# Attention pass: input prefetch depth and placement of the first layer norm and the key projection within a step

A Trainium2 kernel in raw Bass, reviewed for correctness before it was run.

## The reference

~~~python
import numpy as np
import jax
import jax.numpy as jnp
def _softmax(x, axis=-1):
    return jax.nn.softmax(x, axis=axis)
def _gelu(x):
    return jax.nn.gelu(x, approximate=True)
def _silu(x):
    return jax.nn.silu(x)
def _sigmoid(x):
    return jax.nn.sigmoid(x)
def _layernorm(x, axis=-1, eps=1e-05):
    m = jnp.mean(x, axis=axis, keepdims=True)
    v = jnp.var(x, axis=axis, keepdims=True)
    return (x - m) / jnp.sqrt(v + eps)
def _scatter_add(tgt, idx, src, axis=0):
    return tgt.at[idx].add(src)
def _segment_sum(src, seg, n):
    return jax.ops.segment_sum(src, seg, n)
kernel_name = 'mk_flamingo_gated_d1_seqx_r4_9a58f6'
def setup_inputs(seed: int=0):
    np.random.seed(seed)
    _w = jnp.asarray
    def _rec_inputs():
        import jax
        import jax.numpy as jnp
        _rk = jax.random.key(seed)
        x = -0.0002928 + 1 * jax.random.normal(jax.random.fold_in(_rk, 1), (32, 256, 256), jnp.float32)
        _lenS = 256 - jax.random.randint(jax.random.fold_in(_rk, 7), (32,), 0, max(1, 256 // 4) + 1, jnp.int32)
        _lenS2 = 256 - jax.random.randint(jax.random.fold_in(_rk, 8), (32,), 0, max(1, 256 // 4) + 1, jnp.int32)
        _ctx_1024P = jax.random.normal(jax.random.fold_in(_rk, 11), (32, 16, 256), jnp.float32)
        _ctx_1024c = jax.random.dirichlet(jax.random.fold_in(_rk, 511), 0.3 * jnp.ones((16,), jnp.float32), (32, 256))
        _ctx_1024t = jnp.einsum('bsk,bkd->bsd', _ctx_1024c, _ctx_1024P)
        _ctx_1024t = _ctx_1024t * jax.lax.rsqrt(jnp.mean(jnp.square(_ctx_1024t)) + 1e-12) * 0.953939
        ctx_1024 = -1.39393e-06 + 0.999914 * (_ctx_1024t + 0.3 * jax.random.normal(jax.random.fold_in(_rk, 611), (32, 256, 256), jnp.float32))
        _g = jax.random.normal(jax.random.fold_in(_rk, 9001), (2, 1), jnp.float32)
        _g = jnp.sign(_g) * jnp.maximum(jnp.abs(_g), 1.0) + (_g == 0) * 1.0
        g_xattn = _g[0]
        g_ffn = _g[1]
        return (x, ctx_1024, g_xattn, g_ffn)
    x, ctx_1024, g_xattn, g_ffn = _rec_inputs()
    def _L0_xattn_setup():
        import jax, jax.numpy as jnp
        import numpy as np
        EMBED_DIM = 256
        NUM_HEADS = 16
        HEAD_DIM = EMBED_DIM // NUM_HEADS
        def _split_heads(x, B, S):
            return x.reshape(B, S, NUM_HEADS, HEAD_DIM).transpose(0, 2, 1, 3)
        key = jax.random.key(seed)
        ks = jax.random.split(key, 11)
        B, S, D = (2, 512, EMBED_DIM)
        scale = 1.0 / np.sqrt(D)
        inp = {'query': jax.random.normal(ks[0], (B, S, D), jnp.float32), 'key': jax.random.normal(ks[1], (B, S, D), jnp.float32), 'value': jax.random.normal(ks[2], (B, S, D), jnp.float32), 'Wq': jax.random.normal(ks[3], (D, D), jnp.float32) * scale, 'bq': jnp.zeros((D,), jnp.float32), 'Wk': jax.random.normal(ks[4], (D, D), jnp.float32) * scale, 'bk': jnp.zeros((D,), jnp.float32), 'Wv': jax.random.normal(ks[5], (D, D), jnp.float32) * scale, 'bv': jnp.zeros((D,), jnp.float32), 'Wo': jax.random.normal(ks[6], (D, D), jnp.float32) * scale, 'bo': jnp.zeros((D,), jnp.float32)}
        return inp
    _L0_xattn_all = _L0_xattn_setup()
    _L0_xattn_in = {k: v for k, v in _L0_xattn_all.items() if k in ('Wq', 'bq', 'Wk', 'bk', 'Wv', 'bv', 'Wo', 'bo')}
    del _L0_xattn_all
    def _L0_ffn_setup():
        import jax, jax.numpy as jnp
        import numpy as np
        E = 8
        K = 2
        CF = 1.25
        key = jax.random.key(seed)
        kx, kr, kg, ku, kd = jax.random.split(key, 5)
        D, F = (256, 1024)
        x = jax.random.normal(kx, (4, 512, D), dtype=jnp.float32)
        router_w = 0.02 * jax.random.normal(kr, (E, D), dtype=jnp.float32)
        wg = jax.random.normal(kg, (E, D, F), dtype=jnp.float32) / np.sqrt(D)
        wu = jax.random.normal(ku, (E, D, F), dtype=jnp.float32) / np.sqrt(D)
        wd = jax.random.normal(kd, (E, F, D), dtype=jnp.float32) / np.sqrt(F)
        return {'x': x, 'router_w': router_w, 'wg': wg, 'wu': wu, 'wd': wd}
    _L0_ffn_all = _L0_ffn_setup()
    _L0_ffn_in = {k: v for k, v in _L0_ffn_all.items() if k in ('router_w', 'wg', 'wu', 'wd')}
    del _L0_ffn_all
    return {'x': x, 'ctx_1024': ctx_1024, 'g_xattn': g_xattn, 'g_ffn': g_ffn, 'L0_xattn_Wq': _L0_xattn_in['Wq'], 'L0_xattn_bq': _L0_xattn_in['bq'], 'L0_xattn_Wk': _L0_xattn_in['Wk'], 'L0_xattn_bk': _L0_xattn_in['bk'], 'L0_xattn_Wv': _L0_xattn_in['Wv'], 'L0_xattn_bv': _L0_xattn_in['bv'], 'L0_xattn_Wo': _L0_xattn_in['Wo'], 'L0_xattn_bo': _L0_xattn_in['bo'], 'L0_ffn_router_w': _L0_ffn_in['router_w'], 'L0_ffn_wg': _L0_ffn_in['wg'], 'L0_ffn_wu': _L0_ffn_in['wu'], 'L0_ffn_wd': _L0_ffn_in['wd']}
def reference(x, ctx_1024, g_xattn, g_ffn, L0_xattn_Wq, L0_xattn_bq, L0_xattn_Wk, L0_xattn_bk, L0_xattn_Wv, L0_xattn_bv, L0_xattn_Wo, L0_xattn_bo, L0_ffn_router_w, L0_ffn_wg, L0_ffn_wu, L0_ffn_wd):
    import jax
    import jax.numpy as jnp
    def _L0_xattn_ref(query, key, value, Wq, bq, Wk, bk, Wv, bv, Wo, bo):
        import jax, jax.numpy as jnp
        import numpy as np
        EMBED_DIM = 256
        NUM_HEADS = 16
        HEAD_DIM = EMBED_DIM // NUM_HEADS
        def _split_heads(x, B, S):
            return x.reshape(B, S, NUM_HEADS, HEAD_DIM).transpose(0, 2, 1, 3)
        B, S, D = query.shape
        q = _split_heads(query @ Wq + bq, B, S)
        k = _split_heads(key @ Wk + bk, B, S)
        v = _split_heads(value @ Wv + bv, B, S)
        score = jnp.einsum('bhqd,bhkd->bhqk', q, k) / np.sqrt(HEAD_DIM)
        weights = jax.nn.softmax(score, axis=-1)
        attn = jnp.einsum('bhqk,bhkd->bhqd', weights, v)
        out = attn.transpose(0, 2, 1, 3).reshape(B, S, D)
        return out @ Wo + bo
    def _L0_ffn_ref(x, router_w, wg, wu, wd):
        import jax, jax.numpy as jnp
        import numpy as np
        E = 8
        K = 2
        CF = 1.25
        B, L, D = x.shape
        xf = x.reshape(-1, D)
        N = xf.shape[0]
        capacity = max(1, int(CF * N / E))
        logits = xf @ router_w.T
        probs = jax.nn.softmax(logits, axis=-1)
        topw, topi = jax.lax.top_k(probs, K)
        topw = topw / (topw.sum(-1, keepdims=True) + 1e-06)
        fe = topi.reshape(-1)
        fw = topw.reshape(-1)
        ft = jnp.repeat(jnp.arange(N), K)
        order = jnp.lexsort((-fw, fe))
        se, sw, st = (fe[order], fw[order], ft[order])
        counts = jax.ops.segment_sum(jnp.ones_like(se), se, num_segments=E)
        starts = jnp.cumsum(counts) - counts
        rank = jnp.arange(N * K) - starts[se]
        keep = rank < capacity
        pos = jnp.where(keep, rank, capacity)
        disp = jnp.zeros((E, capacity + 1, D), x.dtype).at[se, pos].set(xf[st])
        disp = disp[:, :capacity]
        g = jnp.einsum('ecd,edf->ecf', disp, wg)
        u = jnp.einsum('ecd,edf->ecf', disp, wu)
        eo = jnp.einsum('ecf,efd->ecd', jax.nn.silu(g) * u, wd)
        gathered = eo[se, jnp.minimum(pos, capacity - 1)]
        contrib = gathered * (sw * keep.astype(x.dtype))[:, None]
        out = jnp.zeros_like(xf).at[st].add(contrib)
        return out.reshape(B, L, D)
    x = x + jnp.tanh(g_xattn[0]) * _L0_xattn_ref(_layernorm(x, axis=-1), ctx_1024, ctx_1024, L0_xattn_Wq, L0_xattn_bq, L0_xattn_Wk, L0_xattn_bk, L0_xattn_Wv, L0_xattn_bv, L0_xattn_Wo, L0_xattn_bo)
    x = x + jnp.tanh(g_ffn[0]) * _L0_ffn_ref(_layernorm(x, axis=-1), L0_ffn_router_w, L0_ffn_wg, L0_ffn_wu, L0_ffn_wd)
    return x
_drawn_inputs = setup_inputs
def setup_inputs(seed=0):
    import zlib
    import numpy as np
    out = dict(_drawn_inputs(seed))
    spreads = {'L0_xattn_bq': (0.0, 0.1),
     'L0_xattn_bk': (0.0, 0.1),
     'L0_xattn_bv': (0.0, 0.1),
     'L0_xattn_bo': (0.0, 0.1)}
    factors = {}
    for name, (base, spread) in spreads.items():
        noise = np.random.default_rng([zlib.crc32(name.encode()), seed]).standard_normal(out[name].shape)
        drawn = base * np.exp(spread * noise) if base else spread * noise
        out[name] = jnp.asarray(drawn.astype(out[name].dtype))
    for name, factor in factors.items():
        out[name] = (out[name] * factor).astype(out[name].dtype)
    return out
~~~

## The kernel before

This version passed the check below.

Parts that the change does not touch are left out, as marked.

~~~python
from contextlib import ExitStack
import concourse.bass as bass
from concourse import mybir
P = 128
F32 = mybir.dt.float32
F16 = mybir.dt.float16
I32 = mybir.dt.int32
U32 = mybir.dt.uint32
ALU = mybir.AluOpType
ACT = mybir.ActivationFunctionType
AX_X = mybir.AxisListType.X
B, S, D = 32, 256, 256
H, HD = 16, 16
N = B * S
E, F = 8, 1024
K = 2
CAP = int(1.25 * N / E)
T = N // P
TC = S // P
KC = D // P
HM = H // KC
FC = F // P
EPS = 1e-5
QK_SCALE = 16.0
M_SCALE = QK_SCALE * QK_SCALE
SM_SCALE = 1.0 / HD ** 0.5
KROWS = 96
MROW = KROWS
ROW = D + E
SPARE = P
SLOTS = CAP // P
KEPT = 100.0
PRO, TRIPS, NBUF = 6, 8, 3
LAG_B, LAG_C, LAG_D = 1, 2, 4
STEPS = B + LAG_D + 1
T_USES = (0, 0, LAG_D)
P_USES = (0, 0, LAG_D, LAG_B)
M_USES = (LAG_B + 1, LAG_D + 1, LAG_B)
# ... lines 39 to 46 left out
def run(eng, step):
    for i in range(PRO):
        step(i, i % NBUF, i // NBUF)
    with eng.Fori(0, TRIPS) as trip:
        for r in range(NBUF):
            step(trip * NBUF + (PRO + r), r, trip + PRO // NBUF)
    for i in range(PRO + TRIPS * NBUF, STEPS):
        step(i, i % NBUF, i // NBUF)
def lagged(r, turn, lag):
    q = (r - lag) // NBUF
    return (r - lag) % NBUF, turn + q
def wide(ap, n):
    return ap.unsqueeze(1).to_broadcast([ap.shape[0], n, ap.shape[1]])
def attention(nc, dram, wsel, ident, raw):
    x, ctx, out, rows, rsum, rinv = (dram[k] for k in ("x", "ctx", "out", "rows", "rsum", "rinv"))
    NPT = 4
    with ExitStack() as es:
        def sb(name, shape, dt=F32):
            return es.enter_context(nc.sbuf_tensor(name, shape, dt))
        def pb(name):
            return es.enter_context(nc.psum_tensor(name, [P, 512], F32))
        def sem(name):
            return es.enter_context(nc.semaphore(name))
# ... lines 70 to 88 left out
        mhalf = sb("mhalf", [P, TC])
        xt = sb("xt", [P, NBUF, TC, D])
        ct = sb("ct", [P, NBUF, TC, D])
        st1 = sb("st1", [P, TC, 6])
        mv1 = sb("mv1", [P, TC, 2])
# ... lines 94 to 96 left out
        zT = sb("zT", [P, KC, S])
        cT = sb("cT", [P, NBUF, KC, S])
        q32 = sb("q32", [P, KC, S])
        k32 = sb("k32", [P, KC, S])
# ... lines 101 to 103 left out
        kl = sb("kl", [P, KC, S], F16)
        qa = [sb(f"qa{n}", [P, HM, KC, S], F16) for n in range(NBUF)]
        ka = [sb(f"ka{n}", [P, HM, KC, S], F16) for n in range(NBUF)]
        va = sb("va", [P, NBUF, TC, H, 2 * HD])
        mx = sb("mx", [P, TC, H])
        mrow = sb("mrow", [HM, KC, S], F16)
# ... lines 110 to 112 left out
        rec = sb("rec", [P, H * S // P])
        uc = sb("uc", [P, NBUF, KC, S])
        rb = sb("rb", [P, NBUF, KC, S])
        xr = sb("xr", [P, TC, D])
        xb = sb("xb", [P, TC, D])
# ... lines 118 to 147 left out
        waited = sem("waited")
        fixed = [sem(f"fixed{n}") for n in range(NBUF)]
        raw_in0 = sem("raw_in0")
        router_tp = sem("router_tp")
        t_mm, t_out = sem("t_mm"), sem("t_out")
        p_mm, p_out = sem("p_mm"), sem("p_out")
        m_mm, m_out = sem("m_mm"), sem("m_out")
        x_in = [sem(f"x_in{n}") for n in range(NBUF)]
        c_in = [sem(f"c_in{n}") for n in range(NBUF)]
        st1_done = sem("st1_done")
        mv1_done = sem("mv1_done")
        ve1_done = sem("ve1_done")
        rs1_done = sem("rs1_done")
        z_done = sem("z_done")
        qh_done = sem("qh_done")
        kh_done = sem("kh_done")
# ... lines 164 to 202 left out
        wt_done = sem("wt_done")
        wsel_done = sem("wsel_done")
        rows_out = sem("rows_out")
        N_CONST = 16 * (3 + H + 1 + 2 * KC + 3)
        POOL_CONSTS = 6
        FIXED = 5
        DVE_CONSTS = 6
        def token_rows(t, b, width):
            return t[bass.ts(b, TC), :, 0:width].rearrange("c p n -> p c n")
        block = es.enter_context(nc.Block())
        def alone(eng):
            eng.sem_inc(waited, 1)
        @block.sync
        def _(sp):
            for dst, src in ((wq_raw, dram["wq"]), (wk_raw, dram["wk"]), (wv_sb, dram["wv"])):
                sp.dma_start(dst[:], src.rearrange("(c p) n -> p c n", p=P)).then_inc(const_in, 16)
            for s in range(H):
                c, g, j = s // 8, (s // 4) % 2, s % 4
                p0 = 32 * j + HD * g
                sp.dma_start(wo_sb[p0:p0 + HD, c, :], dram["wo"][s * HD:(s + 1) * HD, :]).then_inc(const_in, 16)
            sp.dma_start(rt_rows[:], dram["router"]).then_inc(const_in, 16)
            with nc.allow_non_contiguous_dma(reason="256 bias values onto partitions, once"):
                for dst, src in ((bq_raw, dram["bq"]), (bk_raw, dram["bk"])):
                    for a in range(KC):
                        sp.dma_start(dst[:, a:a + 1], src[a * P:(a + 1) * P].rearrange("(m d) -> d m", m=HM)
                                     .unsqueeze(2)).then_inc(const_in, 16)
            for dst, src in ((bv_sb, dram["bv"]), (bo_sb, dram["bo"]), (g_raw, dram["g_xattn"])):
                sp.dma_start(dst[:], src.partition_broadcast(P)).then_inc(const_in, 16)
            sp.dma_start(xt[:, 0, :, :], token_rows(x, 0, D)).then_inc(x_in[0], 16)
            sp.dma_start(ct[:, 0, :, :], token_rows(ctx, 0, D)).then_inc(c_in[0], 16)
            def step(i, r, turn):
                if active(i, -1):
                    if due(i - 1):
                        sp.wait_ge(z_done, i - 1)
                    alone(sp)
                    sp.dma_start(xt[:, (r + 1) % NBUF, :, :], token_rows(x, i + 1, D)).then_inc(x_in[(r + 1) % NBUF], 16)
                    if due(i - 1):
                        sp.wait_ge(t_mm, uses(i - 2, T_USES, 1) + 1)
                    alone(sp)
                    sp.dma_start(ct[:, (r + 1) % NBUF, :, :], token_rows(ctx, i + 1, D)).then_inc(c_in[(r + 1) % NBUF], 16)
                if active(i, LAG_C + 1):
                    b = i - LAG_C - 1
                    rr, _ = lagged(r, turn, LAG_C + 1)
                    sp.wait_ge(u_done, 2 * b + 2)
                    for g in range(2):
                        sp.dma_start(rsum.rearrange("(j a c q) -> a j c q", j=4, a=2, c=KC)[g],
                                     u[HD:P:32, g:4:2, :]).then_inc(den_out, 16)
                    if due(b - 2):
                        sp.wait_ge(an_done, b - 2)
                    for g in range(2):
                        for j in range(4):
                            p0 = 32 * j + HD * g
                            sp.dma_start(uc[p0:p0 + HD, rr, :, :], u[32 * j:32 * j + HD, g:4:2, :]).then_inc(uc_in, 16)
                    sp.wait_ge(den_out, 32 * (b + 1))
                    if due(b):
                        sp.wait_ge(rec_done, b)
                    alone(sp)
                    sp.dma_start(den[:], rsum.rearrange("(p n) -> p n", p=P)).then_inc(den_in, 16)
                if active(i, LAG_B + 1):
                    b = i - LAG_B - 1
                    rr, _ = lagged(r, turn, LAG_B + 1)
                    sp.wait_ge(m_out, uses(i, M_USES, 0) + 1)
                    alone(sp)
                    sp.dma_start(qa[rr][MROW:MROW + 1, :, 1, :], mrow[:, 1, :]).then_inc(m_stack[1], 16)
                if active(i, LAG_D - 1):
                    b = i - LAG_D + 1
                    if due(b):
                        sp.wait_ge(xb_done, b)
                    alone(sp)
                    sp.dma_start(xr[:], token_rows(x, b, D)).then_inc(xr_in, 16)
                if active(i, 0):
                    sp.wait_ge(qh_done, i + 1)
                    alone(sp)
                    if isinstance(i, int) and i < NBUF:
                        sp.wait_ge(fixed[i], FIXED)
                    if due(i - 2):
                        sp.wait_ge(k_sc, H * (i - 2))
                    alone(sp)
                    sp.dma_start(qa[r][0:HD, :, :, :], qh[:]).then_inc(q_stack, 16)
                    sp.dma_start(qa[r][2 * HD:3 * HD, :, :, :], qh[:]).then_inc(q_stack, 16)
                    sp.wait_ge(ql_done, i + 1)
                    alone(sp)
                    sp.dma_start(qa[r][HD:2 * HD, :, :, :], ql[:]).then_inc(q_stack, 16)
                if active(i, 0):
                    sp.wait_ge(kh_done, i + 1)
                    alone(sp)
                    sp.dma_start(ka[r][0:HD, :, :, :], kh[:]).then_inc(k_stack, 16)
                    sp.dma_start(ka[r][HD:2 * HD, :, :, :], kh[:]).then_inc(k_stack, 16)
                    sp.wait_ge(kl_done, i + 1)
                    alone(sp)
                    sp.dma_start(ka[r][2 * HD:3 * HD, :, :, :], kl[:]).then_inc(k_stack, 16)
                if active(i, LAG_D + 1):
                    b = i - LAG_D - 1
                    sp.wait_ge(wt_done, b + 1)
                    alone(sp)
                    sp.dma_start(token_rows(rows, b, ROW), zr[:]).then_inc(rows_out, 16)
                if active(i, LAG_D):
                    b = i - LAG_D
                    sp.wait_ge(x1_done, b + 1)
                    alone(sp)
                    sp.dma_start(token_rows(out, b, D), x1[:]).then_inc(x1_out, 16)
                if active(i, LAG_B):
                    rr, _ = lagged(r, turn, LAG_B)
                    sp.wait_ge(m_out, uses(i, M_USES, 2) + 1)
                    alone(sp)
                    sp.dma_start(qa[rr][MROW:MROW + 1, :, 0, :], mrow[:, 0, :]).then_inc(m_stack[0], 16)
                if active(i, LAG_C + 1):
                    b = i - LAG_C - 1
                    rr, _ = lagged(r, turn, LAG_C + 1)
                    sp.wait_ge(rec_done, b + 1)
                    alone(sp)
                    if due(b):
                        sp.wait_ge(rb_in, 16 * b)
                    alone(sp)
                    sp.dma_start(rinv.rearrange("(p n) -> p n", p=P), rec[:]).then_inc(rec_out, 16)
                    sp.wait_ge(rec_out, 16 * (b + 1))
                    alone(sp)
                    sp.dma_start(rb[:, rr, :, :], rinv.rearrange("(j n) -> j n", j=8).unsqueeze(1)
                                 .to_broadcast([8, HD, KC * S])).then_inc(rb_in, 16)
            run(sp, step)
            for n in range(PREP):
                load_weights(sp, dram, raw, 0, n, raw_in0)
            sp.wait_ge(raw_in0, 48)
            sp.wait_ge(x1_out, 16 * B)
            sp.wait_ge(rows_out, 16 * B)
        @block.gpsimd
        def _(pool):
            nc.gpsimd.memset(ident[:], 0.0).then_inc(const_pool, 1)
            pool.wait_ge(const_pool, 1)
            nc.gpsimd.affine_select(out=ident[:], in_=ident[:], compare_op=ALU.not_equal, fill=1.0, base=0,
                                    pattern=[[-1, P]], channel_multiplier=1).then_inc(const_pool, 1)
            nc.gpsimd.iota(iota_e[:], [[1, E]], base=0, channel_multiplier=0,
                           allow_small_or_imprecise_dtypes=True).then_inc(const_pool, 1)
            nc.gpsimd.memset(eps_sb[:], EPS).then_inc(const_pool, 1)
            nc.gpsimd.memset(mhalf[:], -0.5).then_inc(const_pool, 1)
            nc.gpsimd.memset(va[:, :, :, :, HD:2 * HD], 1.0).then_inc(const_pool, 1)
            pool.wait_ge(const_pool, POOL_CONSTS)
            pool.wait_ge(const_dve, DVE_CONSTS)
            def row_scales(b):
                pool.wait_ge(mv1_done, b + 1)
                if due(b):
                    pool.wait_ge(z_done, b)
                nc.gpsimd.tensor_tensor(ve1[:], mv1[:, :, 1], eps_sb[:], ALU.add).then_inc(ve1_done, 1)
                pool.wait_ge(ve1_done, b + 1)
                nc.gpsimd.tensor_tensor(rs1[:], ve1[:], mhalf[:], ALU.pow).then_inc(rs1_done, 1)
            row_scales(0)
            def fixed_rows(n):
                pool.wait_ge(rs1_done, n + 1)
                count = 0
                for t, row0, row1, value in ((qa[n], 32, 64, 0.0), (ka[n], 32, 64, 0.0), (qa[n], 64, 96, 0.0),
                                             (ka[n], 64, 96, 0.0), (ka[n], MROW, MROW + 1, -M_SCALE)):
                    if count:
                        pool.wait_ge(fixed[n], count)
                    if value:
                        nc.gpsimd.memset(t[row0:row1, :, :, :], value).then_inc(fixed[n], 1)
                    else:
                        nc.gpsimd.memset(t[row0:row1, :, :, :].bitcast(F32), 0.0).then_inc(fixed[n], 1)
                    count += 1
                pool.wait_ge(fixed[n], count)
            def step(i, r, turn):
                if isinstance(i, int) and i < NBUF:
                    fixed_rows(i)
                if active(i, LAG_D):
                    b = i - LAG_D
                    rr, _ = lagged(r, turn, LAG_D)
                    pool.wait_ge(uc_in, 128 * (b + 1))
                    pool.wait_ge(rb_in, 16 * (b + 1))
                    if due(b):
                        pool.wait_ge(p_mm, uses(i - 1, P_USES, 2) + 1)
                    nc.gpsimd.tensor_tensor(an[:], uc[:, rr, :, :], rb[:, rr, :, :], ALU.mult).then_inc(an_done, 1)
                    pool.wait_ge(xr_in, 16 * (b + 1))
                    if due(b):
                        pool.wait_ge(x1_done, b)
                    nc.gpsimd.tensor_tensor(xb[:], xr[:], wide(bo_g[:], TC), ALU.add).then_inc(xb_done, 1)
                if active(i, 0):
                    pool.wait_ge(qh_done, i + 1)
                    if due(i):
                        pool.wait_ge(q_stack, 48 * i)
                    nc.gpsimd.tensor_tensor(ql[:], q32[:], qh[:], ALU.subtract).then_inc(ql_done, 1)
                    pool.wait_ge(kh_done, i + 1)
                    if due(i):
                        pool.wait_ge(k_stack, 48 * i)
                    nc.gpsimd.tensor_tensor(kl[:], k32[:], kh[:], ALU.subtract).then_inc(kl_done, 1)
                if active(i, LAG_D):
                    b = i - LAG_D
                    pool.wait_ge(mv2_done, b + 1)
                    if due(b):
                        pool.wait_ge(z2_done, b)
                    nc.gpsimd.tensor_tensor(ve2[:], mv2[:, :, 1], eps_sb[:], ALU.add).then_inc(ve2_done, 1)
                    pool.wait_ge(ve2_done, b + 1)
                    nc.gpsimd.tensor_tensor(rs2[:], ve2[:], mhalf[:], ALU.pow).then_inc(rs2_done, 1)
                if active(i, -1):
                    row_scales(i + 1)
            run(pool, step)
        @block.tensor
        def _(pe):
            pe.wait_ge(const_pool, POOL_CONSTS)
            pe.wait_ge(const_in, N_CONST)
            for c in range(KC):
                last = nc.tensor.transpose(ps_m[:, c * E:(c + 1) * E], rt_rows[:, c * P:(c + 1) * P], ident[0:E, 0:E])
            last.then_inc(router_tp, 1)
            pe.wait_ge(const_dve, DVE_CONSTS)
            def transposes(src):
                for kc in range(KC):
                    for c in range(TC):
                        last = nc.tensor.transpose(ps_t[:, kc * S + c * P:kc * S + (c + 1) * P],
                                                   src[:, c, kc * P:(kc + 1) * P], ident[:])
                return last
            def step(i, r, turn):
                bB, bC, bD = i - LAG_B, i - LAG_C, i - LAG_D
                rB, _ = lagged(r, turn, LAG_B)
                rC, _ = lagged(r, turn, LAG_C)
                def free(out_sem, lags, k):
                    n = uses(i, lags, k)
                    if due(n):
                        pe.wait_ge(out_sem, n)
                def scores(s):
                    if s == 0:
                        pe.wait_ge(q_stack, 48 * (bB + 1))
                        pe.wait_ge(k_stack, 48 * (bB + 1))
                    n = H * bB + s - 1
# ... lines 424 to 456 left out
                    pe.wait_ge(mx_done, H * b + HM * (half + 1))
                    for c in range(TC):
                        last = nc.tensor.transpose(ps_m[0:HM, c * P:(c + 1) * P],
                                                   mx[:, c, half * HM:(half + 1) * HM], ident[:])
                    last.then_inc(m_mm, 1)
                for s in range(H + 2):
                    if s < H and active(i, LAG_B):
                        scores(s)
                    if s < H and active(i, LAG_C):
                        key_scores(s)
                    if s == 0 and active(i, 0):
                        pe.wait_ge(z_done, i + 1)
                        free(t_out, T_USES, 0)
                        transposes(z).then_inc(t_mm, 1)
                    if s == 2 and active(i, LAG_B + 1):
                        max_rows(0, 1, bB - 1)
                    if s == 2 and active(i, 0):
                        pe.wait_ge(t_out, uses(i, T_USES, 0) + 1)
                        free(p_out, P_USES, 0)
                        for m in range(KC):
                            for c in range(KC):
                                last = nc.tensor.matmul(ps_p[:, m * S:(m + 1) * S], wq_sb[:, c, m * P:(m + 1) * P], zT[:, c, :],
                                                        start=(c == 0), stop=(c == KC - 1))
                        last.then_inc(p_mm, 1)
                    if s == 2 and active(i, 0):
                        pe.wait_ge(c_in[r], 16 * (turn + 1))
                        free(t_out, T_USES, 1)
                        transposes(ct[:, r]).then_inc(t_mm, 1)
                    if s == 5 and active(i, 0):
                        pe.wait_ge(t_out, uses(i, T_USES, 1) + 1)
                        free(p_out, P_USES, 1)
                        for m in range(KC):
                            for c in range(KC):
                                last = nc.tensor.matmul(ps_p[:, m * S:(m + 1) * S], wk_sb[:, c, m * P:(m + 1) * P], cT[:, r, c, :],
                                                        start=(c == 0), stop=(c == KC - 1))
                        last.then_inc(p_mm, 1)
                    if s == 9 and active(i, LAG_D):
                        pe.wait_ge(an_done, bD + 1)
                        free(p_out, P_USES, 2)
                        for c in range(TC):
                            for kc in range(KC):
                                last = nc.tensor.matmul(ps_p[:, c * D:(c + 1) * D], an[:, kc, c * P:(c + 1) * P],
                                                        wo_sb[:, kc, :], start=(kc == 0), stop=(kc == KC - 1))
                        last.then_inc(p_mm, 1)
                    if s == 10 and active(i, LAG_B):
                        max_rows(2, 0, bB)
                    if s == 14 and active(i, LAG_B):
                        free(p_out, P_USES, 3)
                        for c in range(TC):
                            for kc in range(KC):
                                last = nc.tensor.matmul(ps_p[:, c * D:(c + 1) * D], cT[:, rB, kc, c * P:(c + 1) * P],
                                                        wv_sb[:, kc, :], start=(kc == 0), stop=(kc == KC - 1))
                        last.then_inc(p_mm, 1)
                    if s == 15 and active(i, LAG_D):
                        pe.wait_ge(z2_done, bD + 1)
                        free(t_out, T_USES, 2)
                        transposes(zr).then_inc(t_mm, 1)
# ... lines 514 to 525 left out
        def _(act):
# ... lines 527 to 529 left out
            def step(i, r, turn):
# ... lines 531 to 539 left out
                    if due(i):
                        act.wait_ge(reused, i)
                    for m in range(KC):
                        last = nc.scalar.activation(dst[:, m, :], ps_p[:, m * S:(m + 1) * S], ACT.Identity,
                                                    bias=bias[:, m:m + 1], scale=QK_SCALE)
                    last.then_inc(p_out, 1)
                for s in range(H + 2):
                    if s < H and active(i, LAG_C):
                        act.wait_ge(k_sc, H * bC + s + 1)
                        n = H * bC + s + 1 - NPT
                        if due(n):
                            act.wait_ge(pv_done, n)
                        nc.scalar.activation(pT[:, s % NPT, :, :], ps_k[s % 2][:].rearrange("p (c q) -> p c q", c=TC),
                                             ACT.Exp, scale=SM_SCALE / M_SCALE).then_inc(p_done, 1)
                    if s == 0 and active(i, 0):
                        act.wait_ge(t_mm, uses(i, T_USES, 0) + 1)
                        if due(i):
                            act.wait_ge(p_mm, uses(i - 1, P_USES, 0) + 1)
                        nc.scalar.copy(zT[:], ps_t[:].rearrange("p (c q) -> p c q", c=KC)).then_inc(t_out, 1)
                    if s == 2 and active(i, LAG_B + 1):
                        max_out(0, 1, bB - 1)
                    if s == 3 and active(i, 0):
                        act.wait_ge(t_mm, uses(i, T_USES, 1) + 1)
                        if due(i - 2):
                            act.wait_ge(p_mm, uses(i - 2, P_USES, 3) + 1)
                        nc.scalar.copy(cT[:, r, :, :], ps_t[:].rearrange("p (c q) -> p c q", c=KC)).then_inc(t_out, 1)
                    if s == 3 and active(i, 0):
                        biased(0, q32, bq_sb, ql_done)
                    if s == 6 and active(i, 0):
                        biased(1, k32, bk_sb, kl_done)
                    if s == 11 and active(i, LAG_B):
                        max_out(2, 0, bB)
                    if s in (9, 17) and active(i, LAG_C):
                        half = 0 if s == 9 else 1
                        act.wait_ge(pv_done, H * bC + HM * (half + 1))
                        if half == 0 and due(bC):
                            act.wait_ge(uc_in, 128 * bC)
                            act.wait_ge(den_out, 32 * bC)
                        nc.scalar.copy(u[:, 2 * half:2 * half + 2, :],
                                       ps_v[:].rearrange("p (g q) -> p g q", g=2)).then_inc(u_done, 1)
                    if s == 16 and active(i, LAG_D):
                        act.wait_ge(t_mm, uses(i, T_USES, 2) + 1)
                        if due(bD):
                            act.wait_ge(m_mm, uses(i, M_USES, 1) + 1)
                        nc.scalar.copy(z2T[:], ps_t[:].rearrange("p (c q) -> p c q", c=KC)).then_inc(t_out, 1)
                    if s == 6 and active(i, LAG_D + 1):
                        b = bD - 1
                        act.wait_ge(ntop_done, b + 1)
                        if due(b):
                            act.wait_ge(w2_done, b)
                        for c in range(TC):
                            last = nc.scalar.activation(ex[:, c, :], top[:, c, :], ACT.Exp,
                                                        bias=ntop[:, c:c + 1], accum_out=esum[:, c:c + 1])
                        last.then_inc(ex_done, 1)
            run(act, step)
        @block.vector
        def _(dve):
# ... lines 597 to 611 left out
            def row_moments(b, r, turn):
                dve.wait_ge(x_in[r], 16 * (turn + 1))
                for c in range(TC):
                    last = nc.vector.bn_stats(st1[:, c, :], xt[:, r, c, :])
                last.then_inc(st1_done, 1)
                dve.wait_ge(st1_done, b + 1)
                alone(dve)
                for c in range(TC):
                    last = nc.vector.bn_aggr(mv1[:, c, :], st1[:, c, :])
                last.then_inc(mv1_done, 1)
            def normed(b, r):
                dve.wait_ge(rs1_done, b + 1)
                if due(b):
                    dve.wait_ge(t_mm, uses(b - 1, T_USES, 0) + 1)
                for c in range(TC):
                    last = nc.vector.tensor_scalar(z[:, c, :], xt[:, r, c, :], mv1[:, c, 0:1], rs1[:, c:c + 1],
                                                   ALU.subtract, ALU.mult)
                last.then_inc(z_done, 1)
            row_moments(0, 0, 0)
            normed(0, 0)
            def step(i, r, turn):
                bB, bD = i - LAG_B, i - LAG_D
                rB, _ = lagged(r, turn, LAG_B)
                def logits_top(b):
                    logits = ps_m[:, 0:TC * E].rearrange("p (c e) -> p c e", c=TC)
                    dve.wait_ge(m_mm, uses(i, M_USES, 1) + 1)
                    if due(b):
                        dve.wait_ge(ex_done, b)
                    alone(dve)
                    for c in range(TC):
                        last = nc.vector.max(top[:, c, :], logits[:, c, :])
                    last.then_inc(top_done, 1)
                    dve.wait_ge(top_done, b + 1)
                    alone(dve)
                    for c in range(TC):
                        last = nc.vector.max_index(tix[:, c, :], top[:, c, :], logits[:, c, :])
# ... lines 648 to 680 left out
                for s in range(H):
# ... lines 682 to 699 left out
                        dve.wait_ge(p_out, uses(i, P_USES, 1) + 1)
                        if due(i):
                            dve.wait_ge(k_stack, 48 * i)
                        nc.vector.tensor_copy(kh[:], k32[:]).then_inc(kh_done, 1)
                    if s == 9 and active(i, LAG_C + 1):
                        b = i - LAG_C - 1
                        dve.wait_ge(den_in, 16 * (b + 1))
                        if due(b):
                            dve.wait_ge(rec_out, 16 * b)
                        nc.vector.reciprocal(rec[:], den[:]).then_inc(rec_done, 1)
                    if s == 10 and active(i, LAG_D):
                        dve.wait_ge(p_mm, uses(i, P_USES, 2) + 1)
                        dve.wait_ge(xb_done, bD + 1)
                        if due(bD):
                            dve.wait_ge(x1_out, 16 * bD)
                        nc.vector.scalar_tensor_tensor(out=x1[:], in0=ps_p[:].rearrange("p (c n) -> p c n", c=TC),
                                                       scalar=g_tanh[:, 0:1], in1=xb[:], op0=ALU.mult,
                                                       op1=ALU.add).then_inc(p_out, 1)
                    if s == 11 and active(i, LAG_D):
                        dve.wait_ge(p_out, uses(i, P_USES, 2) + 1)
                        for c in range(TC):
                            last = nc.vector.bn_stats(st2[:, c, :], x1[:, c, :])
                        last.then_inc(x1_done, 1)
                        dve.wait_ge(x1_done, bD + 1)
                        alone(dve)
                        for c in range(TC):
                            last = nc.vector.bn_aggr(mv2[:, c, :], st2[:, c, :])
                        last.then_inc(mv2_done, 1)
                    if s == 12 and active(i, -1):
                        row_moments(i + 1, (r + 1) % NBUF, turn + (r + 1) // NBUF)
                    if s == 14 and active(i, -1):
                        normed(i + 1, (r + 1) % NBUF)
                    if s == 13 and active(i, LAG_D):
                        dve.wait_ge(rs2_done, bD + 1)
                        if due(bD):
                            dve.wait_ge(rows_out, 16 * bD)
                        for c in range(TC):
                            last = nc.vector.tensor_scalar(zr[:, c, 0:D], x1[:, c, :], mv2[:, c, 0:1], rs2[:, c:c + 1],
                                                           ALU.subtract, ALU.mult)
                        last.then_inc(z2_done, 1)
                    if s == 15 and active(i, LAG_B):
                        dve.wait_ge(p_mm, uses(i, P_USES, 3) + 1)
                        if due(bB - 2):
                            dve.wait_ge(pv_done, H * (bB - 2))
                        nc.vector.tensor_tensor(va[:, rB, :, :, 0:HD],
                                                ps_p[:].rearrange("p (c h d) -> p c h d", c=TC, h=H),
                                                bv_sb[:].rearrange("p (h d) -> p h d", h=H).unsqueeze(1)
                                                .to_broadcast([P, TC, H, HD]), ALU.add).then_inc(p_out, 1)
            run(dve, step)
Z_SCALE = 16.0
W_SCALE = 64.0
H_SCALE = 16.0
CH = 2
CHUNKS = SLOTS // CH
CS = CH * P
PAIRS = FC // 2
GW = KC * F
WCOLS = 2 * GW + FC * D
PREP = 3
OH = 8
OHG = T // OH
# ... lines 761 to 765 left out
def experts(nc, dram, wsel, ident, raw):
    out_rows, rows = dram["out_rows"], dram["rows_flat"]
    BITS = range(29, -1, -1)
    with ExitStack() as es:
        def sb(name, shape, dt=F32):
            return es.enter_context(nc.sbuf_tensor(name, shape, dt))
        def pb(name):
            return es.enter_context(nc.psum_tensor(name, [P, 512], F32))
        def sem(name):
            return es.enter_context(nc.semaphore(name))
# ... lines 776 to 880 left out
        CONSTS = 19
        def alone(eng):
            eng.sem_inc(waited, 1)
        def all_pairs(eng, pair):
# ... lines 885 to 892 left out
        def _(sp):
# ... lines 894 to 900 left out
            def pair(j):
                for ep in range(2):
                    e = j * 2 + ep
                    for n in range(PREP):
                        if later(e):
                            sp.wait_ge(wh_done, PREP * e + n + 1)
                            alone(sp)
                            sp.wait_ge(wl_done, PREP * e + n + 1)
                            alone(sp)
                            load_weights(sp, dram, raw, e + 1, n, raw_in[n])
            all_pairs(sp, pair)
        @block.gpsimd
        def _(pool):
# ... lines 914 to 943 left out
            def gather(nn, par, e, ep, q):
                if due(nn - 1):
                    pool.wait_ge(z_mm, nn - 1)
                    alone(pool)
                    pool.wait_ge(wsc_done, nn - 1)
                    alone(pool)
                if q == 0:
                    pool.wait_ge(idx_done, e + 1)
                    alone(pool)
                for c in range(CH):
                    t = q * CH + c
# ... lines 955 to 957 left out
            def scatter(nn, par, ep, q):
                pool.wait_ge(y_done, nn + 1)
                alone(pool)
                if q == 0 and ep == 0 and not due(nn):
                    pool.wait_ge(zero_out, 16)
                for c in range(CH):
                    t = q * CH + c
                    if due(nn * 2 + c):
                        pool.wait_ge(added, 32 * nn + 16 * c)
                        alone(pool)
                    nc.gpsimd.indirect_dma_start(
                        out=out_rows, out_offset=bass.IndirectOffsetOnAxis(ap=sidx[ep][:, t:t + 1], axis=0),
# ... lines 970 to 1288 left out
def block_program(nc, x, ctx, g_xattn, g_ffn, wq, bq, wk, bk, wv, bv, wo, bo, router, wg, wu, wd, out):
# ... lines 1290 to 1295 left out
    dram["rows_flat"] = nc.dram_tensor("rows", [N, ROW], F32).ap()
    dram["rows"] = dram["rows_flat"].rearrange("(t p) n -> t p n", p=P)
    dram["rsum"] = nc.dram_tensor("rsum", [H * S], F32).ap()
    dram["rinv"] = nc.dram_tensor("rinv", [H * S], F32).ap()
    dram["wflat"] = nc.dram_tensor("wflat", [E * P * T], F32).ap()
    with ExitStack() as es:
        wsel = es.enter_context(nc.sbuf_tensor("wsel", [P, E, T], F32))
        ident = es.enter_context(nc.sbuf_tensor("ident", [P, P], F32))
        raw = es.enter_context(nc.sbuf_tensor("raw", [P, WCOLS], F32))
        attention(nc, dram, wsel, ident, raw)
        experts(nc, dram, wsel, ident, raw)
_INS = ["x", "ctx_1024", "g_xattn", "g_ffn", "L0_xattn_Wq", "L0_xattn_bq", "L0_xattn_Wk", "L0_xattn_bk",
        "L0_xattn_Wv", "L0_xattn_bv", "L0_xattn_Wo", "L0_xattn_bo", "L0_ffn_router_w", "L0_ffn_wg",
        "L0_ffn_wu", "L0_ffn_wd"]
def kernel(**inputs):
# ... lines 1311 to 1315 left out
    for name in _INS:
        a = np.ascontiguousarray(inputs[name])
        arrays[f"in_{name}"] = a
        args.append(nc.dram_tensor(f"in_{name}", a.shape, mybir.dt.from_np(a.dtype), kind="ExternalInput").ap())
    args.append(nc.dram_tensor("out_rows", (N + SPARE, D), F32, kind="ExternalOutput").ap())
# ... lines 1321 to 1324 left out
~~~

## The change

The change takes the first layer norm off the critical path between steps. Token rows of `x` are now fetched two batches ahead through the three existing `xt` buffers. The moments and the normalisation of batch i+1 move from late in the vector engine's step to slots 1 and 3, with the Pool engine computing the row scales at the start of its step. The key projection and its biased copy each move one slot later to spread the work.

~~~diff
--- before.py
+++ after.py
@@ -227,16 +227,18 @@
                         sp.dma_start(dst[:, a:a + 1], src[a * P:(a + 1) * P].rearrange("(m d) -> d m", m=HM)
                                      .unsqueeze(2)).then_inc(const_in, 16)
             for dst, src in ((bv_sb, dram["bv"]), (bo_sb, dram["bo"]), (g_raw, dram["g_xattn"])):
                 sp.dma_start(dst[:], src.partition_broadcast(P)).then_inc(const_in, 16)
-            sp.dma_start(xt[:, 0, :, :], token_rows(x, 0, D)).then_inc(x_in[0], 16)
+            for n in range(2):
+                sp.dma_start(xt[:, n, :, :], token_rows(x, n, D)).then_inc(x_in[n], 16)
             sp.dma_start(ct[:, 0, :, :], token_rows(ctx, 0, D)).then_inc(c_in[0], 16)
             def step(i, r, turn):
+                if active(i, -2):
+                    if due(i):
+                        sp.wait_ge(z_done, i)
+                    alone(sp)
+                    sp.dma_start(xt[:, (r + 2) % NBUF, :, :], token_rows(x, i + 2, D)).then_inc(x_in[(r + 2) % NBUF], 16)
                 if active(i, -1):
-                    if due(i - 1):
-                        sp.wait_ge(z_done, i - 1)
-                    alone(sp)
-                    sp.dma_start(xt[:, (r + 1) % NBUF, :, :], token_rows(x, i + 1, D)).then_inc(x_in[(r + 1) % NBUF], 16)
                     if due(i - 1):
                         sp.wait_ge(t_mm, uses(i - 2, T_USES, 1) + 1)
                     alone(sp)
                     sp.dma_start(ct[:, (r + 1) % NBUF, :, :], token_rows(ctx, i + 1, D)).then_inc(c_in[(r + 1) % NBUF], 16)
@@ -346,9 +348,9 @@
                 pool.wait_ge(ve1_done, b + 1)
                 nc.gpsimd.tensor_tensor(rs1[:], ve1[:], mhalf[:], ALU.pow).then_inc(rs1_done, 1)
             row_scales(0)
             def fixed_rows(n):
-                pool.wait_ge(rs1_done, n + 1)
+                pool.wait_ge(rs1_done, n + 2)
                 count = 0
                 for t, row0, row1, value in ((qa[n], 32, 64, 0.0), (ka[n], 32, 64, 0.0), (qa[n], 64, 96, 0.0),
                                              (ka[n], 64, 96, 0.0), (ka[n], MROW, MROW + 1, -M_SCALE)):
                     if count:
@@ -359,8 +361,10 @@
                         nc.gpsimd.memset(t[row0:row1, :, :, :].bitcast(F32), 0.0).then_inc(fixed[n], 1)
                     count += 1
                 pool.wait_ge(fixed[n], count)
             def step(i, r, turn):
+                if active(i, -1):
+                    row_scales(i + 1)
                 if isinstance(i, int) and i < NBUF:
                     fixed_rows(i)
                 if active(i, LAG_D):
                     b = i - LAG_D
@@ -390,10 +394,8 @@
                         pool.wait_ge(z2_done, b)
                     nc.gpsimd.tensor_tensor(ve2[:], mv2[:, :, 1], eps_sb[:], ALU.add).then_inc(ve2_done, 1)
                     pool.wait_ge(ve2_done, b + 1)
                     nc.gpsimd.tensor_tensor(rs2[:], ve2[:], mhalf[:], ALU.pow).then_inc(rs2_done, 1)
-                if active(i, -1):
-                    row_scales(i + 1)
             run(pool, step)
         @block.tensor
         def _(pe):
             pe.wait_ge(const_pool, POOL_CONSTS)
@@ -481,9 +483,9 @@
                     if s == 2 and active(i, 0):
                         pe.wait_ge(c_in[r], 16 * (turn + 1))
                         free(t_out, T_USES, 1)
                         transposes(ct[:, r]).then_inc(t_mm, 1)
-                    if s == 5 and active(i, 0):
+                    if s == 6 and active(i, 0):
                         pe.wait_ge(t_out, uses(i, T_USES, 1) + 1)
                         free(p_out, P_USES, 1)
                         for m in range(KC):
                             for c in range(KC):
@@ -564,9 +566,9 @@
                             act.wait_ge(p_mm, uses(i - 2, P_USES, 3) + 1)
                         nc.scalar.copy(cT[:, r, :, :], ps_t[:].rearrange("p (c q) -> p c q", c=KC)).then_inc(t_out, 1)
                     if s == 3 and active(i, 0):
                         biased(0, q32, bq_sb, ql_done)
-                    if s == 6 and active(i, 0):
+                    if s == 7 and active(i, 0):
                         biased(1, k32, bk_sb, kl_done)
                     if s == 11 and active(i, LAG_B):
                         max_out(2, 0, bB)
                     if s in (9, 17) and active(i, LAG_C):
@@ -724,11 +726,11 @@
                         alone(dve)
                         for c in range(TC):
                             last = nc.vector.bn_aggr(mv2[:, c, :], st2[:, c, :])
                         last.then_inc(mv2_done, 1)
-                    if s == 12 and active(i, -1):
+                    if s == 1 and active(i, -1):
                         row_moments(i + 1, (r + 1) % NBUF, turn + (r + 1) // NBUF)
-                    if s == 14 and active(i, -1):
+                    if s == 3 and active(i, -1):
                         normed(i + 1, (r + 1) % NBUF)
                     if s == 13 and active(i, LAG_D):
                         dve.wait_ge(rs2_done, bD + 1)
                         if due(bD):
~~~

## The check

The check is the build for the chip, then a run in the instruction-level simulator with its race detector on. The run must end, and the outputs must be finite and agree with the reference within bounds. The ways it can end:

A. it passes
B. a data race: two accesses to the same memory (SBUF, PSUM or DRAM) that nothing orders, a PSUM bank conflict among them
C. a semaphore race: a wait that different increments can meet, or an increment or clear that is not ordered with a wait and can change what the wait sees
D. deadlock or hang: instructions wait on each other for ever, whether the build finds the cycle, the simulator stops, or the run times out
E. NaN or inf turns up in an output or on the way
F. wrong values: finite, but they differ from the reference by more than the check allows
G. a read of memory that was never written or still holds another tile's data, or an access out of bounds
H. the build refuses the kernel: no space, an operand or instruction that the hardware rules do not allow, or a check of the builder such as low-precision accumulation
I. the chip stops the program with an error

## The review, before the run

**xt ring.**
- Batches 0 and 1 are loaded before the loop, and steps 0 to 29 load 2 to 31. `active(i, -2)` should end at i = 29, which is also the last step of the `Fori` (6 + 24 steps). Nothing is loaded twice or missed.
- Step i overwrites slot (i+2)%3, which held batch i-1. Its last reader is `normed(i-1)`, and `sp.wait_ge(z_done, i)` means exactly that `normed` 0..i-1 has finished. At i = 0, slot 2 is fresh.
- `x_in[n]` never has two loads in flight, because the reload follows a `normed` that had already seen the earlier count. The `turn` arithmetic in `row_moments` is unchanged and matches.

**st1, mv1, ve1, rs1 (single buffers).**
- `row_moments(i+1)` comes after `normed(i)` on the vector queue. `normed(i)` waited on `rs1_done`, so Pool has already read `mv1`.
- Step 0 is the tight case: `normed(0)` reads `mv1`, and `bn_aggr` for batch 1 writes it with no scores in between. The wait `st1_done >= 2` lies between them, on a later instruction of the same in-order engine. The kernel relies on that completion order everywhere (`last.then_inc`).
- `rs1` and `ve1` are protected by `pool.wait_ge(z_done, b)`.

**z.** `normed(i+1)` in slot 3 waits for `t_mm >= uses(i, T_USES, 0) + 1`, which is PE slot 0 of the same step. That depends on `normed(i)` in the previous step and on stacks filled in step i-1. There is no cycle.

**Pool order.**
- Pool step i now opens by waiting for `mv1_done >= i+2`, reached in vector slot 1 of step i. That slot needs x batch i+1 (SP step i-1) and early scores, which need `q_stack` and `k_stack` from SP step i-1. None of these needs Pool step i.
- SP's `xb_done` wait at step i now reaches through this path, but the `m_stack[1]` transfer precedes it on SP. `key_scores(8)` is not held up.
- Vector slot 3 needs Pool to have finished step i-1, whose last input is `mv2_done` from vector slot 11 of that step.
- `fixed_rows(n)` follows `row_scales(n+1)`, so `rs1_done >= n+2` is the count already issued. Step 0 resolves because `x_in[1]` is loaded up front. `fixed[n]` still reaches 5 before SP writes the stacks.

**Key projection, PE 5 to 6 and ACT 6 to 7.**
- The order of uses of `ps_p` is unchanged: q at 2, k at 6, output at 9, v at 14. The `p_mm` and `p_out` counts therefore hold.
- ACT slot 7 first runs `Exp` 7, which needs key scores 7. If the omitted `scores` code uses two banks, as `n = H * bB + s - 1` suggests, scores 7 needs only row maxima 0 to 5.
- The vector `kh` copy waits for this `p_out`. It is listed just before slot 9, so those maxima should precede it.

**Least trusted place.** ACT slot 6 still runs the router exponential, which waits on `ntop_done`. It used to follow `biased(1, ...)` and now precedes it. If the vector engine ran `kh` before `logits_top` in a step, `kh` would wait for ACT slot 7 while ACT slot 6 waited for `ntop_done`, a deadlock. The call to `logits_top` is not shown. All vector code after `kh` is visible and does not contain it, so it is listed earlier, although its slot number is hidden. An ACT consumer in slot 6 implies a producer near slot 4 or 5, ahead of `kh` near 7 or 8. The order is then safe.

**Rest.** `ct` loads keep their `t_mm` guard, and `cT`, `k32` and `kl` guards refer to earlier steps. Shapes, dtypes, allocations and arithmetic are unchanged, so numerics should be identical. In the last steps the new blocks stop together at batch 31.

Chances: A 88, B 3, C 2, D 5, E 0.3, F 0.7, G 0.5, H 0.4, I 0.1.

Forecast: A.

## The result

The version passed the check.

## An earlier try

An earlier version of this change failed with a data race:

~~~text
RaceCondition: Serialization hazard (Pool instruction with Q7 core 2 writing SBUF partitions 32-47 then Pool instruction with Q7 core 0 writing SBUF partitions 32-47): the earlier instruction is Pool instruction #15 and engine Pool is only synchronized with Pool instructions through #14 when the current instruction issues; two Q7 cores both reading, or both writing, the same 16 SBUF partitions at the same time can corrupt data and hang the Pool engine (seen on trn2 hardware). Make the Pool engine wait for the earlier instruction's completion before it issues the current one.
Earlier instruction:
I-901 :  PL TensorTensor wait:S[ve1_done]>=2 out=[dt.float32@rs1_set:[[2, 128], [1, 2]]] in=[dt.float32@ve1_set:[[2, 128], [1, 2]], dt.float32@mhalf_set:[[2, 128], [1, 2]]] op=AluOpType.pow  update:S[rs1_done]++1
Current instruction:
I-903 :  PL Memset wait:S[rs1_done]>=1 out=[dt.float32@qa0_set+65536:[[2048, 32], [1, 2048]]] mode=Const constant=0  update:S[fixed0]++1
~~~

From that version to this one:

~~~diff
--- before.py
+++ after.py
@@ -343,19 +343,19 @@
             def row_scales(b):
                 pool.wait_ge(mv1_done, b + 1)
                 if due(b):
                     pool.wait_ge(z_done, b)
                 nc.gpsimd.tensor_tensor(ve1[:], mv1[:, :, 1], eps_sb[:], ALU.add).then_inc(ve1_done, 1)
                 pool.wait_ge(ve1_done, b + 1)
                 nc.gpsimd.tensor_tensor(rs1[:], ve1[:], mhalf[:], ALU.pow).then_inc(rs1_done, 1)
             row_scales(0)
             def fixed_rows(n):
-                pool.wait_ge(rs1_done, n + 1)
+                pool.wait_ge(rs1_done, n + 2)
                 count = 0
                 for t, row0, row1, value in ((qa[n], 32, 64, 0.0), (ka[n], 32, 64, 0.0), (qa[n], 64, 96, 0.0),
                                              (ka[n], 64, 96, 0.0), (ka[n], MROW, MROW + 1, -M_SCALE)):
                     if count:
                         pool.wait_ge(fixed[n], count)
                     if value:
                         nc.gpsimd.memset(t[row0:row1, :, :, :], value).then_inc(fixed[n], 1)
                     else:
                         nc.gpsimd.memset(t[row0:row1, :, :, :].bitcast(F32), 0.0).then_inc(fixed[n], 1)
@@ -478,19 +478,19 @@
                         for m in range(KC):
                             for c in range(KC):
                                 last = nc.tensor.matmul(ps_p[:, m * S:(m + 1) * S], wq_sb[:, c, m * P:(m + 1) * P], zT[:, c, :],
                                                         start=(c == 0), stop=(c == KC - 1))
                         last.then_inc(p_mm, 1)
                     if s == 2 and active(i, 0):
                         pe.wait_ge(c_in[r], 16 * (turn + 1))
                         free(t_out, T_USES, 1)
                         transposes(ct[:, r]).then_inc(t_mm, 1)
-                    if s == 5 and active(i, 0):
+                    if s == 6 and active(i, 0):
                         pe.wait_ge(t_out, uses(i, T_USES, 1) + 1)
                         free(p_out, P_USES, 1)
                         for m in range(KC):
                             for c in range(KC):
                                 last = nc.tensor.matmul(ps_p[:, m * S:(m + 1) * S], wk_sb[:, c, m * P:(m + 1) * P], cT[:, r, c, :],
                                                         start=(c == 0), stop=(c == KC - 1))
                         last.then_inc(p_mm, 1)
                     if s == 9 and active(i, LAG_D):
                         pe.wait_ge(an_done, bD + 1)
@@ -561,19 +561,19 @@
                     if s == 2 and active(i, LAG_B + 1):
                         max_out(0, 1, bB - 1)
                     if s == 3 and active(i, 0):
                         act.wait_ge(t_mm, uses(i, T_USES, 1) + 1)
                         if due(i - 2):
                             act.wait_ge(p_mm, uses(i - 2, P_USES, 3) + 1)
                         nc.scalar.copy(cT[:, r, :, :], ps_t[:].rearrange("p (c q) -> p c q", c=KC)).then_inc(t_out, 1)
                     if s == 3 and active(i, 0):
                         biased(0, q32, bq_sb, ql_done)
-                    if s == 6 and active(i, 0):
+                    if s == 7 and active(i, 0):
                         biased(1, k32, bk_sb, kl_done)
                     if s == 11 and active(i, LAG_B):
                         max_out(2, 0, bB)
                     if s in (9, 17) and active(i, LAG_C):
                         half = 0 if s == 9 else 1
                         act.wait_ge(pv_done, H * bC + HM * (half + 1))
                         if half == 0 and due(bC):
                             act.wait_ge(uc_in, 128 * bC)
                             act.wait_ge(den_out, 32 * bC)
~~~

## Which parts matter

Each of these was run through the same check:

- the change without its part at lines 231 to 238 (from `sp.dma_start(xt[:, 0, :, :], token_rows(x, 0, D)).then_inc(x_in[0], 16`) of the kernel before: passed the check
- the change without its part at lines 350 to 350 (from `pool.wait_ge(rs1_done, n + 1)`) of the kernel before: failed with a data race ("RaceCondition: Serialization hazard (Pool instruction with Q7 core 2 writing SBUF partitions 32-47 then Pool instruction with Q7 core 0 writing SBUF partitions 32-47): the earlier instruction is Pool instruction #15 and engine Pool is only synchronized with Pool instructions through #14 when the current instruction issues; two Q7 cores both reading, or both writing, the same 16 SBUF partitions at the same time can corrupt data and hang the Pool engine (seen on trn2 hardware). Make the Pool engine wait for the earlier instruction's completion before it is")
- the change without its part at lines 363 to 363 (from `if isinstance(i, int) and i < NBUF:`) of the kernel before: deadlocked ("DeadlockException: Deadlock detected! / simulate(): machine quiescent with 10 timeline(s) still parked — deadlock: /   core 0 I-1208: parked on SemWait { wait: SyncWait { sync_type: semaphore, id: 131, ant_name: Some("q_stack"), wait_mode: sem_ge_imm, wait_value: Some(48), wait_reg: None }, receive_overhead_ns: 12 }")

## Why

**The Pool wait in `fixed_rows`.** This is the place the runs decide. Before the change, `fixed_rows(n)` in step n came after `row_scales(0)` to `row_scales(n)`, so `rs1_done` would reach n + 1. The new step opens with `row_scales(i + 1)`, which adds one more `pow` on `rs1` ahead of the memsets. The wait must therefore name n + 2, as `pool.wait_ge(rs1_done, n + 2)` does: 2, 3 and 4 for n = 0, 1, 2.

With n + 1 the wait is met by an older increment and leaves the newest `pow` in flight. The earlier try failed exactly there. Its message pairs the `pow` that waits `S[ve1_done]>=2`, from `row_scales(1)`, with a memset that waits `S[rs1_done]>=1`, from `fixed_rows(0)`. The two writes touch different bytes. The hazard is that core 2 and core 0 both write partitions 32-47. The memset starts at partition 32 of `qa[0]`, and the message gives those partitions to core 0 there and to core 2 in the `pow`.

The earlier try also had the key projection at slots 5 and 6. The run that restores only line 350 gives the same error with slots 6 and 7, so the wait alone decides this failure.

**The opposite slip.** Without the new call at the head of the step, Pool reaches `fixed_rows(0)` with only `row_scales(0)` done. `rs1_done` is 1 and the wait asks for 2. No later Pool code can supply the second increment, because Pool is parked at this wait ahead of all of it; the old call at the end of the step, which the change also takes out, would have stood behind the wait too. `fixed[0]` then never reaches 5, and SP in step 0 stops before it starts the `qa` copies, already at `sp.wait_ge(qh_done, i + 1)`: the vector engine waits in `normed(1)`, ahead of the `qh` copy, for the same second increment of `rs1_done`. The run deadlocked with a wait on `q_stack` for 48 parked. That fits `scores(0)` in PE's step 1, though the message names no engine. The call and the count have to move together.

**The `xt` ring.** Step i loads batch i + 2 into slot (i + 2) % 3, which held batch i - 1. `sp.wait_ge(z_done, i)` means `normed(0)` to `normed(i - 1)` are complete, so the last reader has gone. The old i - 1 would have named only `normed(0)` to `normed(i - 2)` in that wait. SP's `qh_done` wait in step i - 1 also stands behind `normed(i - 1)`, so whether the old count would have raced is not shown (not run). The deeper prefetch is not needed for correctness: without that part the kernel passed.

**The single buffers `st1`, `mv1`, `rs1`, `z`.** `normed(b)` waits for `rs1_done >= b + 1`, and Pool reached that only after reading `mv1`. The next `row_moments` follows on the vector queue, and its `st1_done` wait stands between `normed`'s reads and the new `bn_aggr`. `rs1` is rewritten only after `pool.wait_ge(z_done, b)`. `z` is rewritten only after PE's transposes in slot 0 of the same step, through `t_mm`.

**Pool's new first wait.** In step i it asks for `mv1_done >= i + 2`, which the vector engine gives in slot 1 of step i. In the code shown, what that slot needs from Pool comes from step i - 1 or earlier, so no cycle closes.

**Not settled.** The move of the key projection to slots 6 and 7 was not run on its own. It keeps the order of `ps_p` uses: q, k, output, v. Whether slots 5 and 6 would also pass with the corrected wait is not shown. Slots 1 and 3 on the vector engine were not varied either. The position of `logits_top` is in lines left out; the pass shows that the run did not deadlock, not where the call stands.

## On a chip

Nothing shown ran on a chip, so whether the earlier norm and deeper prefetch save time there is open. The Trainium skill's GPSIMD page says consecutive Pool instructions are not a barrier between Q7 cores, so the order on silicon rests on waits like the one for `rs1_done`; the tool message says a missing one can corrupt data and hang the Pool engine.

## The review in hindsight

The forecast was right. The deciding step was "`fixed_rows(n)` follows `row_scales(n+1)`, so `rs1_done >= n+2` is the count already issued": it recounted the increments in the new Pool order. That shows the wait can be met, and the same count names the newest `pow`.

One real gap remains. It checked that n + 2 is reachable but did not say why it is needed: n + 1 leaves a `pow` in flight while another core writes the same partitions, which is the failure two runs show. It gave its least trust to the order of `kh` and `logits_top` instead.

It also wrote "Step 0 resolves because `x_in[1]` is loaded up front". That holds for this version, in which no step loads batch 1. The run without the prefetch part also passed, because there the old first block of SP's step 0 loads batch 1 early enough.

## What to carry to other kernels

When a call that increments a semaphore moves ahead of a wait on that semaphore, recount the wait: one too few can leave the newest instruction in flight, and one too many can park the engine before the increment it needs. On the Pool engine, check neighbouring instructions that start at different partitions even when their tensors differ, because different Q7 cores may serve the same partitions. Consecutive Pool instructions are not a barrier; check that the wait covers the latest earlier instruction that touches those partitions.
